# A change to a kernel

A Trainium2 kernel in raw Bass. Each change is traced through the code before it is run; then its result is given, and at the end why.

## The inputs

From the reference program:

~~~python
kernel_name = 'mk_seq_postln_d1_jaxref_r8_44db34'
~~~

The reference program's inputs, by name, type and shape:

~~~text
L0_attn_hidden_states: float32 [2, 1024, 512]
L0_attn_up_w: float32 [128, 512]
L0_attn_gate_w: float32 [128, 512]
L0_attn_local_point: float32 [128]
L0_attn_local_approx_output: float32 [512, 128]
L0_attn_fuse_weight: float32 [512, 128, 6]
L0_attn_discount_factor: float32 [6]
L0_attn_ffn_gate_w: float32 [1248, 512]
L0_attn_ffn_up_w: float32 [1248, 512]
L0_attn_ffn_down_w: float32 [512, 1248]
L0_ffn_c1_w: float32 [16, 512]
L0_ffn_c2_w: float32 [1792, 16]
L0_ffn_w1: float32 [1792, 512]
L0_ffn_w2t: float32 [1792, 512]
~~~

## The kernel

This version passes the check below. Parts that the changes do not touch are left out, as marked.

~~~python
from contextlib import ExitStack, contextmanager
import concourse.bass as bass
from concourse import mybir
F32 = mybir.dt.float32
F16 = mybir.dt.float16
BF16 = mybir.dt.bfloat16
I32 = mybir.dt.int32
U8 = mybir.dt.uint8
ALU = mybir.AluOpType
ACT = mybir.ActivationFunctionType
AX = mybir.AxisListType
P = 128
TOKENS, H, S, G = 2048, 512, 128, 6
F1, F2, RANK, SPARSITY = 1248, 1792, 16, 32
THD, EPS = 2.5, 1e-5
KC = H // P
GT = 512
GROUPS = TOKENS // GT
TPG = GT // P
C1 = -(-F1 // P)
C2 = F2 // P
U1, U2 = C1 // 2, C2 // 2
# ... lines 23 to 35 left out
TERMS = G + 1
RING = 3
XT_AT = W2_AT
FUSE_AT = XT_AT + 2 * KC * GT
UG_AT = FUSE_AT + (TERMS + 1) * H
TERM_AT = UG_AT + KC * 2 * S
UNUSED_AT = TERM_AT + TERMS * GT
# ... lines 43 to 48 left out
PEAK_W1, PEAK_W2 = GROUPS, GROUPS + 1
LOWER = 2.0 ** 34
class Steps:
    def __init__(self, engine, sem):
        self.engine, self.sem, self.base, self.n = engine, sem, 0, 0
    def did(self, instruction):
        instruction.then_inc(self.sem, 1)
        self.n += 1
    def settle(self):
        self.engine.wait_ge(self.sem, self.base + self.n)
# ... lines 59 to 66 left out
def program(nc, x, x_t, ug_t, point, discount, fuse_t, w1_all, c1_rep, c2_rep, w2_all, consts, out):
    ctx = ExitStack()
    with ctx:
        def sb(name, shape, dt):
            return ctx.enter_context(nc.sbuf_tensor(name, shape, dt))
        def sem(name):
            return ctx.enter_context(nc.semaphore(name))
# ... lines 74 to 76 left out
        xs = sb("xs", [P, GROUPS * 2 * KC * GT], F16)
# ... lines 78 to 80 left out
        c1_parts = sb("c1_parts", [P, 2 * KC * P], F16)
# ... lines 82 to 94 left out
        w_part = sc[:, 8:12]
# ... lines 96 to 108 left out
        fuse_scale = small[:, 31:31 + TERMS]
# ... lines 110 to 112 left out
        xt = [words(XT_AT + i * KC * GT, KC * GT) for i in range(2)]
        fuse_raw = [words(FUSE_AT + (m + 1) * H, H) for m in range(TERMS)]
        ug = words(UG_AT, KC * 2 * S)
# ... lines 116 to 118 left out
        def term_part(m, part, a=0, n=GT):
            at = 2 * (TERM_AT + m * GT) + part * GT + a
            return big16[:, at:at + n]
        taylor_sum = [words(UNUSED_AT + t * H, H) for t in range(TPG)]
        term = [work32[:, i * GT:(i + 1) * GT] for i in range(RING)]
        delta, keep, delta_keep = [work32[:, (RING + i) * GT:(RING + i + 1) * GT] for i in range(3)]
# ... lines 125 to 132 left out
        def x_part16(g, part, kc, a=0, n=GT):
            return xs[:, bass.ds(g * (2 * KC * GT) + ((part * KC + kc) * GT + a), n)]
        act32 = [work32[:, j * GT:(j + 1) * GT] for j in range(2)]
        def act_part(pair, j, part, a=0, n=GT):
            return work[:, bass.ds((pair % 2) * (4 * GT) + (4 * GT + (2 * j + part) * GT + a), n)]
        def spare_x(g, a, n):
            return xs[:, g * 2 * KC * GT + a:g * 2 * KC * GT + a + n]
        c2_raw = spare_x(GROUPS - 2, 0, 2 * F2).bitcast(F32)
        c1_raw = spare_x(GROUPS - 1, 0, 2 * KC * P).bitcast(F32)
        c2_round = spare_x(GROUPS - 1, 2 * KC * P, F2).bitcast(BF16)
# ... lines 143 to 145 left out
        z_rest = words(a32 + H, P)
        z_hi = big16[:, a16 + 256:a16 + 384].bitcast(BF16)
        z_mid = big16[:, a16 + 384:a16 + 512].bitcast(BF16)
        z_stack = big16[:, a16 + 512:a16 + 640].bitcast(BF16)
        hit = [big16[:, a16 + 640 + i * PICK_COLS:a16 + 640 + (i + 1) * PICK_COLS] for i in range(2)]
        rank = [big16[:, a16 + 1536 + i * PICK_COLS:a16 + 1536 + (i + 1) * PICK_COLS] for i in range(2)]
        block_max = [words(a32 + H + 1216 + i * 16, PB) for i in range(2)]
        lower16 = words(a32 + H + 1248, P // 2).bitcast(BF16)
        assert a32 + H + 1248 + P // 2 <= W1_AT
        mask_at = 2 * (W1_AT + 5 * W1_SLOT)
        mask = big16[:, mask_at:mask_at + TPG * 2 * P].bitcast(BF16)
        def bank(name):
            return ctx.enter_context(nc.psum_tensor(name, [P, 512], F32))
        pa, pb, pick_a, pick_b = bank("pa"), bank("pb"), bank("pick_a"), bank("pick_b")
        acc = [bank(f"acc{t}") for t in range(TPG)]
        pick_bank = [pick_a, pick_b]
        fuse_in = [sem(f"fuse_in{i}") for i in range(3)]
        vectors_in, const_in, small_in, c2_in = [sem(n) for n in ("vectors_in", "const_in", "small_in", "c2_in")]
        first_in = [sem(f"first_in{kc}") for kc in range(KC)]
        xt_in = [sem("xt_in0"), sem("xt_in1")]
        rows_in = [sem(f"rows_in{g}") for g in range(GROUPS)]
        w1_in = [sem("w1_in0"), sem("w1_in1")]
        w2_in = [sem(f"w2_in{i}") for i in range(5)]
        out_done = sem("out_done")
        u_ready, delta_pre_ready, taylor_ready = sem("u_ready"), sem("delta_pre_ready"), sem("taylor_ready")
        term_used = sem("term_used")
        gate_ready, up_ready, down_ready = sem("gate_ready"), sem("up_ready"), sem("down_ready")
        x1t_ready, z_ready, score_ready = sem("x1t_ready"), sem("z_ready"), sem("score_ready")
        hid_ready, sparse_ready = sem("hid_ready"), sem("sparse_ready")
        factor_ready, fuse_hi, u_copied, xhi_ready = sem("factor_ready"), sem("fuse_hi"), sem("u_copied"), sem("xhi_ready")
        term_hi, c2_cast = sem("term_hi"), sem("c2_cast")
        point_negated = sem("point_negated")
        sum_copied, rows_started = sem("sum_copied"), sem("rows_started")
        silu_ready, act_hi = sem("silu_ready"), sem("act_hi")
        w1_hi, w2_hi = sem("w1_hi"), sem("w2_hi")
        x1_hi, x1t_copied, c1_hi = sem("x1_hi"), sem("x1t_copied"), sem("c1_hi")
        act_lo, peak_ready, term_lo = sem("act_lo"), sem("peak_ready"), sem("term_lo")
        fuse_lo = sem("fuse_lo")
        vstep = sem("vstep")
        delta_ready, terms_ready, banks_added = sem("delta_ready"), sem("terms_ready"), sem("banks_added")
        term_scaled, fuse_scaled, c2_rest = sem("term_scaled"), sem("fuse_scaled"), sem("c2_rest")
        max_part, x_scaled, w_scaled, xlo_ready = sem("max_part"), sem("x_scaled"), sem("w_scaled"), sem("xlo_ready")
        w1_lo, w2_lo, swiglu_ready = sem("w1_lo"), sem("w2_lo"), sem("swiglu_ready")
        x1_ready, x1_lo, z_stacked, score_used = sem("x1_ready"), sem("x1_lo"), sem("z_stacked"), sem("score_used")
        c1_scaled, c1_lo = sem("c1_scaled"), sem("c1_lo")
        f_scaled, t_scaled = sem("f_scaled"), sem("t_scaled")
        c2_stacked, mask_ready, rows_out = sem("c2_stacked"), sem("mask_ready"), sem("rows_out")
        W1_BEFORE = 2
        W1_BEFORE_UP = {(0, 0): (2, 3), (0, 1): (3, 4), (1, 0): (4, 5), (1, 1): (5, 6), (2, 0): (6, 7), (2, 1): (7, 8), (3, 0): (9, 10)}
        W1_AFTER_UP = {(2, 1): (8, 9)}
        W2_PIECES = ((2, 5), (5, 8), (8, 12), (0, 2), (12, C2))
        W2_PLAN = (0, 1, 3, 4, 8, 9, 11, 12, C2)
        N1 = GROUPS * C1
# ... lines 199 to 205 stand in the diff
            return (pb, pick_b)[g % 2]
        def apart(engine, passed):
            engine.sem_inc(passed, 1)
        block = ctx.enter_context(nc.Block())
        @block.sync
        def _(sp):
            for kc in range(KC):
                sp.dma_start(ug[:, kc * 2 * S:(kc + 1) * 2 * S], ug_t[:, kc * 2 * S:(kc + 1) * 2 * S]).then_inc(first_in[kc], 16)
                sp.dma_start(xt[0][:, kc * GT:(kc + 1) * GT], x_t[:, kc, 0:GT]).then_inc(first_in[kc], 16)
            def load_xt(g):
                sp.dma_start(xt[g % 2].rearrange("p (k t) -> p k t", k=KC),
                             x_t[:, :, g * GT:(g + 1) * GT]).then_inc(xt_in[g % 2], 16)
            def load_rows(g):
                sp.dma_start(rows[:, g * TPG:(g + 1) * TPG, :],
                             x[g * GT:(g + 1) * GT, :].rearrange("(t p) m -> p t m", p=P)).then_inc(rows_in[g], 16)
            for dst, src in ((point_sb[:, :], point), (disc_sb[:, :], discount)):
                sp.dma_start(dst, src).then_inc(vectors_in, 16)
# ... lines 223 to 229 stand in the diff
            half = C1 // 2 * W1_SLOT
            def load_w1(i):
                sp.dma_start(w1_raw[:, i * half:(i + 1) * half], w1_all[:, i * half:(i + 1) * half]).then_inc(w1_in[i], 16)
            load_w1(0)
            for g in (2, 3):
                sp.wait_ge(delta_pre_ready, g - 1)
                sp.wait_ge(xlo_ready, g - 1)
                load_xt(g)
                load_rows(g - 1)
            load_w1(1)
            load_rows(3)
            sp.wait_ge(rows_started, GROUPS * TPG)
            for i, (c0, c1) in enumerate(W2_PIECES):
                if c0 == 0:
                    sp.wait_ge(xlo_ready, GROUPS)
                if c1 == C2:
                    sp.wait_ge(w1_lo, 3 * C1)
                sp.dma_start(w2_raw[:, c0 * W2_SLOT:c1 * W2_SLOT], w2_all[:, c0 * W2_SLOT:c1 * W2_SLOT]).then_inc(w2_in[i], 16)
            for g in range(GROUPS - 1):
                sp.wait_ge(rows_out, TPG * (g + 1))
                sp.dma_start(out[g * GT:(g + 1) * GT, :].rearrange("(t p) m -> p t m", p=P),
                             rows[:, g * TPG:(g + 1) * TPG, :]).then_inc(out_done, 16)
            for t in range(TPG):
                tile = (GROUPS - 1) * TPG + t
                sp.wait_ge(rows_out, tile + 1)
                sp.dma_start(out[tile * P:(tile + 1) * P, :], rows[:, tile, :]).then_inc(out_done, 16)
            sp.wait_ge(out_done, 16 * (GROUPS - 1 + TPG))
        @block.tensor
        def _(pe):
            def split_product(dst, weights, g, stop=True):
                apart(pe, tensor_passed)
                for kc in range(KC):
                    for wp, xp in ((0, 0), (0, 1), (1, 0)):
                        mm = nc.tensor.matmul(dst[:, :], weights(wp)(kc * P, P), x_part16(g, xp, kc),
                                              start=(kc == 0 and wp == xp), stop=(stop and kc == KC - 1 and wp == 1))
                return mm
            def second_product(pair, j, weights, first, last, done=None, free=None):
                for t in range(TPG):
                    if free is not None:
                        pe.wait_ge(banks_added, free(t))
                    if t == 0 or free is not None:
                        apart(pe, tensor_passed)
                    for ap, wp in ((0, 0), (0, 1), (1, 0)):
                        mm = nc.tensor.matmul(acc[t][:, :], act_part(pair, j, ap, t * P, P), weights(wp)(0, H),
                                              start=(first and ap == wp), stop=(last and ap == 1))
                    if done is not None:
                        mm.then_inc(done, 1)
            ug_v = ug.rearrange("p (k s) -> p k s", k=KC)
            def peaks(i, parts, dst):
                pe.wait_ge(max_part, PEAK_PARTS[i])
                if i == 0:
                    pe.wait_ge(const_in, 16)
                for c, part in enumerate(parts):
                    mm = nc.tensor.matmul(dst[:, c * P:(c + 1) * P], part.broadcast_to([P, P]), ident32, start=True, stop=True)
                mm.then_inc(peak_ready, 1)
            def group_peaks(g):
                pe.wait_ge(delta_ready, g + 1)
                parts = [x_part[:, g:g + 1], t_part[:, g:g + 1]]
                if g == 1:
# ... lines 289 to 303 stand in the diff
                    if col == 0 and g == 1:
                        group_peaks(0)
            def taylor(g):
                for m in range(TERMS):
                    pe.wait_ge(term_lo, g * TERMS + m + 1)
                    if g == 0:
                        pe.wait_ge(fuse_lo, m + 1)
                    for t in range(TPG):
                        if m == 0 and g:
                            pe.wait_ge(sum_copied, (g - 1) * TPG + t + 1)
                        for tp, fp in ((0, 0), (0, 1), (1, 0)):
                            mm = nc.tensor.matmul(acc[t][:, :], term_part(m, tp, t * P, P), fuse_part(m, fp),
                                                  start=(m == 0 and tp == fp), stop=(m == G and tp == 1))
                        if m == G:
                            mm.then_inc(taylor_ready, 1)
                    if m < G:
                        mm.then_inc(term_used, 1)
                    if g + 1 < GROUPS and m == (4 if g == 2 else G):
                        group_peaks(g + 1)
                    if g == 3 and m == 5:
                        peaks(PEAK_W1, [w_part[:, 0:1]], pick_b)
# ... lines 325 to 329 left out
            def transposes(tile, dst, free):
                pe.wait_ge(x1_lo, tile + 1)
                pe.wait_ge(score_used, free)
                for part in range(2):
                    for kc in range(KC):
                        mm = nc.tensor.transpose(dst[:, :].bitcast(F16)[:, part * H + kc * P:part * H + (kc + 1) * P],
                                                 x1_part[part][:, kc * P:(kc + 1) * P], ident16[:, :])
                mm.then_inc(x1t_ready, 1)
            def z_product(tile, g, t, dst, free):
                pe.wait_ge(score_used, free)
                pe.wait_ge(x1t_copied, tile + 1)
                for kc in range(KC):
                    for wp, xp in ((0, 0), (0, 1), (1, 0)):
                        mm = nc.tensor.matmul(dst[:, 0:P], c1_parts[:, (wp * KC + kc) * P:(wp * KC + kc + 1) * P],
                                              x_part16(g, xp, kc, t * P, P),
                                              start=(kc == 0 and wp == xp), stop=(kc == KC - 1 and wp == 1))
                mm.then_inc(z_ready, 1)
            def scores(tile, k, dst):
# ... lines 348 to 354 stand in the diff
                    if not (start and j == 0):
                        pe.wait_ge(silu_ready, n)
# ... lines 357 to 362 stand in the diff
                        scores(tile, 2 * j, pick_a)
                    if not (start and j == 0):
                        pe.wait_ge(swiglu_ready, n)
                    if converted:
                        pe.wait_ge(w1_lo, 3 * n + 2)
                    split_product(pb, lambda part: w1_part(s, 1, part), g).then_inc(up_ready, 1)
                    if tile is not None:
                        if j == 1:
                            pe.wait_ge(score_used, tile * PICKS + (PICKS + 2))
                        scores(tile, 2 * j + 1, pick_b)
            def down(g, u, kind, tile=None):
                before = g * U1 + u - 1
                for j in range(2):
                    m = before * 2 + j
                    slot = (C1 - 1 - j) - (u - 1) * 2 if kind != "last" else 1 - j
                    pe.wait_ge(act_lo, m + 1)
                    first, last = kind == "first" and j == 0, kind == "last" and j == 1
                    second_product(before, j, lambda part: w1_part(slot, 2, part), first, last,
                                   done=down_ready if last else None,
                                   free=(lambda t: added(1, g - 1, t)) if first else None)
                    if tile is not None:
                        if j == 0:
                            transposes(tile, pick_a, tile * PICKS + 3)
                        else:
                            z_product(tile, g - 1, u - 1, pick_b, tile * PICKS + 4)
            def group1(g):
                def t(u):
                    return (g - 1) * TPG + (u - 1)
                unit1(g, 1)
                down(g, 1, "first", t(1))
                with pe.Fori(2, U1) as u:
                    unit1(g, u, t(u - 1))
                    down(g, u, "middle", t(u))
            pe.wait_ge(xlo_ready, 1)
# ... lines 397 to 405 stand in the diff
                    pe.wait_ge(w1_lo, 3 * 2 * u)
                    down(0, u, "first" if u == 1 else "middle")
            pe.wait_ge(c1_lo, 1)
            pe.wait_ge(c2_stacked, 1)
            pe.wait_ge(xlo_ready, GROUPS)
            unit1(1, 0)
            down(1, 0, "last")
            with pe.Fori(1, GROUPS - 1) as g:
                group1(g)
                unit1(g + 1, 0, g * TPG - 1)
                down(g + 1, 0, "last")
            group1(GROUPS - 1)
            def second2(g, u, kind, after_first):
                before = g * U2 + u - 1
                for j in range(2):
                    c = (u - 1) * 2 + j if kind != "last" else C2 - 2 + j
                    pe.wait_ge(act_lo, N1 + before * 2 + j + 1)
                    first, last = kind == "first" and j == 0, kind == "last" and j == 1
                    second_product(before + GROUPS * U1, j, lambda part: w2_part(c, 1, part), first, last,
# ... lines 425 to 437 left out
            def unit2(g, u, after_first, after_hidden, after_third, kind, start=False, by_tile=False):
# ... lines 439 to 444 left out
                if kind == "phase 1":
                    before = GROUPS * U1 - 1
# ... lines 447 to 470 left out
            def z2(tile):
                return lambda: z_product(tile, GROUPS - 1, tile - (GROUPS - 1) * TPG, pick_b, tile * PICKS + 4)
# ... lines 473 to 493 left out
            for t in range(TPG):
                for j in range(2):
                    for ap, wp in ((0, 0), (0, 1), (1, 0)):
                        mm = nc.tensor.matmul(acc[t][:, :], act_part(before + GROUPS * U1, j, ap, t * P, P),
# ... lines 498 to 500 left out
        def _(act):
            act.wait_ge(vectors_in, 16 * 2)
            act.activation(factor, disc_sb[:, :], ACT.Exp, scale=-1.0).then_inc(factor_ready, 1)
            def fuse_high(m):
                if m:
                    act.wait_ge(fuse_lo, m)
                act.activation(fuse_part(m, 0), fuse_raw[m], ACT.Copy, scale=fuse_scale[:, m:m + 1]).then_inc(fuse_hi, 1)
            def x_hi(g, i):
                act.wait_ge(x_scaled, g + 1)
                act.activation(xs[:, bass.ds(g * (2 * KC * GT), KC * GT)], xt[i], ACT.Copy,
                               scale=x_scale[:, bass.ds(g, 1)]).then_inc(xhi_ready, 1)
# ... lines 512 to 518 left out
            def copy_sums(g):
                for t in range(TPG):
# ... lines 521 to 523 left out
                    act.activation(taylor_sum[t], acc[t][:, :], ACT.Copy, scale=t_inv[:, g:g + 1]).then_inc(sum_copied, 1)
            def terms_high(g):
                act.wait_ge(u_ready, g + 1)
                act.wait_ge(term_scaled, g + 1)
                if g:
                    act.wait_ge(term_lo, g * TERMS + 1 - RING)
                act.activation(term[g * TERMS % RING], u_bank(g)[:, :], ACT.Copy, scale=t_in[:, g:g + 1]).then_inc(u_copied, 1)
                for m in range(TERMS):
                    n = g * TERMS + m
                    if m:
                        act.wait_ge(terms_ready, g * G + m)
                    else:
                        act.wait_ge(u_copied, g + 1)
                    if g and m < G:
                        act.wait_ge(term_used, (g - 1) * G + m + 1)
                    elif g:
                        act.wait_ge(taylor_ready, g * TPG)
                    act.activation(term_part(m, 0), term[n % RING], ACT.Copy).then_inc(term_hi, 1)
                    if g == 0 and m < G:
# ... lines 543 to 550 stand in the diff
                    for k in range(3):
                        if d:
                            act.wait_ge(w1_lo, 3 * (d - 1) + k + 1)
                        act.activation(w1_part(s, k, 0)(0, H), w1_raw[:, s * W1_SLOT + k * H:s * W1_SLOT + (k + 1) * H],
                                       ACT.Copy, scale=w_scale[:, 0:1]).then_inc(w1_hi, 1)
            make_delta(0)
            act.wait_ge(fuse_scaled, 1)
            fuse_high(0)
            terms_high(0)
            make_delta(1)
            x_hi(0, 0)
            copy_sums(0)
            terms_high(1)
            make_delta(2)
            act.wait_ge(c1_scaled, 1)
            act.activation(c1_parts[:, 0:KC * P], c1_raw, ACT.Copy, scale=c1_scale).then_inc(c1_hi, 1)
            act.wait_ge(c2_in, 16)
            act.activation(c2_round, c2_raw, ACT.Copy).then_inc(c2_cast, 1)
# ... lines 569 to 575 left out
            def swiglu(g, u, start=False, tile=None, slots=None):
                pair = g * U1 + u
                for j in range(2):
# ... lines 579 to 584 left out
                    if slots is not None:
# ... lines 586 to 588 left out
                    act.activation(act_part(pair, j, 0), act32[j], ACT.Copy).then_inc(act_hi, 1)
                    if slots is not None:
                        slots(1, j)
                    if tile is not None:
# ... lines 593 to 596 left out
            def x1_high(tile):
                act.wait_ge(x1_ready, tile + 1)
                apart(act, act_passed)
                act.activation(x1_part[0], rows[:, bass.ds(tile, 1), :].rearrange("p a m -> p (a m)"), ACT.Copy,
                               scale=X1_SCALE).then_inc(x1_hi, 1)
            def x1t_copy(g, t, src):
                act.wait_ge(x1t_ready, g * TPG + (t + 1))
                apart(act, act_passed)
                dst = xs[:, bass.ds(g * (2 * KC * GT), 2 * KC * GT)].rearrange("p (k t) -> p k t", k=2 * KC)
                act.activation(dst[:, :, bass.ds(t * P, P)], src[:, :].bitcast(F16).rearrange("p (k t) -> p k t", k=2 * KC),
                               ACT.Copy).then_inc(x1t_copied, 1)
            def w2_high(c0, c1):
                act.wait_ge(w_scaled, 2)
                with act.Fori(c0, c1) as c:
                    for k in range(2):
                        act.wait_ge(w2_lo, c * 2 + (k + 1))
                        apart(act, act_passed)
                        act.activation(w2_part(c, k, 0)(0, H), big32[:, bass.ds(c * W2_SLOT + (W2_AT + W2_SHIFT + k * H), H)],
                                       ACT.Copy, scale=w_scale[:, 1:2]).then_inc(w2_hi, 1)
            def prepare(u):
                def go(at, j):
                    if at == 0:
                        if (u, j) in W1_BEFORE_UP:
                            w1_high(*W1_BEFORE_UP[u, j])
                    elif (u, j) in W1_AFTER_UP:
                        w1_high(*W1_AFTER_UP[u, j])
# ... lines 623 to 633 stand in the diff
                return go
            def prepare_w2(i):
                w2_high(W2_PLAN[i], W2_PLAN[i + 1])
            for u in range(U1):
                swiglu(0, u, start=(u == 0), slots=prepare(u))
            swiglu(1, 0, slots=lambda at, j: prepare_w2(4 + 2 * j + at))
            act.wait_ge(w2_lo, 2 * C2 + 4)
            with act.Fori(1, GROUPS - 1) as g:
                with act.Fori(1, U1) as u:
                    swiglu(g, u, tile=g * TPG + u - (TPG + 1))
                swiglu(g + 1, 0)
            with act.Fori(1, U1) as u:
                swiglu(GROUPS - 1, u, tile=u + (GROUPS - 1) * TPG - (TPG + 1))
            def hidden(g, u, t=None):
                for j in range(2):
                    n = g * C2 + u * 2 + j
# ... lines 650 to 653 left out
                    act.activation(act_part(GROUPS * U1 + g * U2 + u, j, 0), (pa, pb)[j][:, :], ACT.Relu,
                                   scale=HID_SCALE).then_inc(act_hi, 1)
                if t is not None:
# ... lines 657 to 668 left out
        def _(pool):
# ... lines 670 to 672 left out
            def terms_low(g):
                for m in range(TERMS):
                    n = g * TERMS + m
# ... lines 676 to 688 left out
            with pool.Fori(0, GROUPS * (U1 + U2)) as u:
# ... lines 690 to 692 left out
        def _(dve):
# ... lines 694 to 711 left out
            def peaks(i, n, src):
                dve.wait_ge(peak_ready, i + 1)
                step(v.tensor_reduce(peak[:, 0:n], src[:, 0:n * P].rearrange("p (n k) -> p n k", n=n), axis=AX.X, op=ALU.max))
                settle()
# ... lines 716 to 719 left out
            def rest_c2():
                dve.wait_ge(c2_cast, 1)
                v.scalar_tensor_tensor(out=c2_raw, in0=c2_round, scalar=c2_later, in1=c2_raw,
                                       op0=ALU.mult, op1=ALU.add).then_inc(c2_rest, 1)
            def stack_c2():
                dve.wait_ge(c2_cast, 2)
                v.scalar_tensor_tensor(out=c2_stack[:, :], in0=c2_round, scalar=c2_last, in1=c2_raw,
                                       op0=ALU.mult, op1=ALU.add).then_inc(c2_stacked, 1)
# ... lines 728 to 741 left out
            def scale_phase1():
                peaks(PEAK_W1, 1, pick_b)
# ... lines 744 to 753 left out
                step(v.tensor_scalar(down_out, spare, w_inv[:, 0:1], None, ALU.mult))
                settle()
            def fuse_max(i):
                m0, m1 = FUSE_LOADS[i]
                dve.wait_ge(fuse_in[i], 16)
                step(v.tensor_reduce(f_part[:, i:i + 1], words(FUSE_AT + (m0 + 1) * H, (m1 - m0) * H), axis=AX.X, op=ALU.max,
                                     apply_absolute_value=True))
            def scale_fuse():
                dve.wait_ge(factor_ready, 1)
                step(v.tensor_reduce(factor_max, factor, axis=AX.X, op=ALU.max))
                settle()
                step(v.tensor_reduce(f_max, f_part, axis=AX.X, op=ALU.max))
                settle()
                step(v.scalar_tensor_tensor(out=f_max, in0=factor_max, scalar=1.0, in1=f_max, op0=ALU.max, op1=ALU.mult))
                settle()
                power_scales(f_max, f_exp, f_scale, f_inv, f_scaled)
                dve.wait_ge(f_scaled, 1)
# ... lines 771 to 786 stand in the diff
                settle()
                step(v.tensor_scalar(k_two, d_max, THD, 1.0, ALU.min, ALU.max))
                step(v.tensor_tensor(d_two, d_max, d_max, ALU.mult))
                settle()
                step(v.tensor_tensor(k_two, k_two, k_two, ALU.mult))
                step(v.tensor_tensor(d_two, d_two, d_two, ALU.mult))
                settle()
                step(v.scalar_tensor_tensor(out=d_two, in0=d_two, scalar=1.0, in1=k_two, op0=ALU.max, op1=ALU.mult))
                settle()
                step(v.scalar_tensor_tensor(out=d_two, in0=d_two, scalar=f_inv, in1=u_max, op0=ALU.mult, op1=ALU.mult))
                settle()
                v.tensor_copy(t_part[:, g:g + 1], d_two).then_inc(max_part, 1)
                step(v.scalar_tensor_tensor(out=keep, in0=delta, scalar=-THD, in1=delta, op0=ALU.is_ge, op1=ALU.mult))
                settle()
                step(v.scalar_tensor_tensor(out=delta_keep, in0=delta, scalar=THD, in1=keep, op0=ALU.is_le, op1=ALU.mult))
            def scale_terms(g):
                peaks(g, 3 if g == 1 else 2, delta_bank(g))
# ... lines 804 to 806 left out
            def make_terms(g):
                for m in range(1, TERMS):
                    n = g * TERMS + m
# ... lines 810 to 815 left out
                    if m == 5:
                        settle()
                    v.tensor_tensor(term[n % RING], term[(n - 1) % RING], delta_keep if m >= 5 else delta,
                                    ALU.mult).then_inc(terms_ready, 1)
                    if g == 0:
                        fuse_low(m)
                    else:
                        between_terms(g, m)
            def fuse_low(m):
                dve.wait_ge(fuse_hi, m + 1)
                v.scalar_tensor_tensor(out=fuse_part(m, 1), in0=fuse_raw[m], scalar=fuse_scale[:, m:m + 1], in1=fuse_part(m, 0),
                                       op0=ALU.mult, op1=ALU.subtract).then_inc(fuse_lo, 1)
            def between_terms(g, m):
                if g == 1:
                    if m == 2:
                        x_low(1)
                    elif m == 3:
# ... lines 833 to 840 stand in the diff
                dve.wait_ge(xhi_ready, g + 1)
                lo = xs[:, ((g * 2 + 1) * KC) * GT:((g * 2 + 2) * KC) * GT]
                hi = xs[:, (g * 2 * KC) * GT:((g * 2 + 1) * KC) * GT]
                v.scalar_tensor_tensor(out=lo, in0=xt[g % 2], scalar=x_scale[:, g:g + 1], in1=hi,
                                       op0=ALU.mult, op1=ALU.subtract).then_inc(xlo_ready, 1)
            def scale_c1():
                power_scales(peak[:, 2:3], c1_exp, c1_scale, c1_inv, c1_scaled)
            def low_c1():
                dve.wait_ge(c1_hi, 1)
                v.scalar_tensor_tensor(out=c1_parts[:, KC * P:2 * KC * P], in0=c1_raw, scalar=c1_scale,
                                       in1=c1_parts[:, 0:KC * P], op0=ALU.mult, op1=ALU.subtract).then_inc(c1_lo, 1)
            for g in range(GROUPS):
                if g == 0:
                    dve.wait_ge(vectors_in, 16 * 2)
                    v.tensor_scalar(point_sb[:, 0:1], point_sb[:, 0:1], -1.0, None, ALU.mult).then_inc(point_negated, 1)
                    x_max(0)
                    fuse_max(0)
                if g == 1:
                    x_low(0)
                if g >= 2:
# ... lines 861 to 867 stand in the diff
                if g in (1, 2):
                    w1_max(g - 1)
                scale_terms(g)
                power_scales(peak[:, 0:1], x_exp[:, g:g + 1], x_scale[:, g:g + 1], x_inv[:, g:g + 1], x_scaled)
                if g == 0:
                    fuse_low(0)
                make_terms(g)
                if g == 0:
                    x_max(1)
                    small_constants()
                    dve.wait_ge(small_in, 16)
                    v.tensor_reduce(c1_part, c1_raw, axis=AX.X, op=ALU.max, apply_absolute_value=True).then_inc(max_part, 1)
            settle()
            v.tensor_reduce(w_part[:, 0:1], w1_part_max, axis=AX.X, op=ALU.max).then_inc(max_part, 1)
            scale_phase1()
            scale_phase1_sums()
# ... lines 884 to 971 left out
            def w2_peak():
                settle()
                v.tensor_reduce(w_part[:, 2:3], w2_part_max, axis=AX.X, op=ALU.max).then_inc(max_part, 1)
            def scale_phase2():
                peaks(PEAK_W2, 1, pick_b)
                power_scales(peak[:, 0:1], w_exp[:, 1:2], w_scale[:, 1:2], w_inv[:, 1:2], w_scaled)
                settle()
                dve.wait_ge(w_scaled, 2)
                step(v.scalar_tensor_tensor(out=hid_out, in0=w_inv[:, 1:2], scalar=2.0 ** 8, in1=w_inv[:, 1:2],
                                            op0=ALU.mult, op1=ALU.mult))
            for u in range(U1):
                for j in range(2):
                    if (u, j) in W1_BEFORE_UP:
                        w1_low(*W1_BEFORE_UP[u, j])
                    if u == U1 - 1:
                        if j == 0:
                            scale_phase2()
                        w2_low(W2_PLAN[2 * j], W2_PLAN[2 * j + 1])
                    swiglu(0, u, j)
# ... lines 991 to 1001 stand in the diff
                    elif (u, j) == (2, 1):
                        w2_max(1)
                    elif (u, j) == (3, 0):
                        w2_max(2)
                    elif (u, j) == (3, 1):
                        w2_max(3)
                        w2_max(4)
                        w2_peak()
                    if u == U1 - 1:
                        w2_low(W2_PLAN[2 * j + 1], W2_PLAN[2 * j + 2])
            for j in range(2):
                w2_low(W2_PLAN[4 + 2 * j], W2_PLAN[5 + 2 * j])
                swiglu(1, 0, j)
                w2_low(W2_PLAN[5 + 2 * j], W2_PLAN[6 + 2 * j])
            dve.wait_ge(w2_lo, 2 * C2 + 4)
            step(v.tensor_scalar(lower16, ident32, -LOWER, None, ALU.mult))
            def unit1(g, u, tile, nxt=None):
                stack_z(tile, pick_b)
                pick(tile, 0, pick_a)
                swiglu(g, u, 0)
                pick(tile, 1, pick_b)
                if nxt is not None:
                    x1_low(nxt)
                pick(tile, 2, pick_a)
                swiglu(g, u, 1)
                pick(tile, 3, pick_b)
            TILE_STEPS = Z_STEPS + PICKS * PICK_STEPS
            def group1(g):
# ... lines 1030 to 1034 left out
                with steps.loop(2, U1, TILE_STEPS) as u:
                    unit1(g, u, (g - 1) * TPG + (u - 2), (g - 1) * TPG + (u - 1))
            dve.wait_ge(w2_lo, 2 * C2 + 4)
            take(0, down_ready, down_out[:, 0:1])
            with steps.loop(1, GROUPS - 1, NORM_STEPS + TPG * TILE_STEPS) as g:
                group1(g)
                unit1(g + 1, 0, g * TPG - 1)
                take(g, down_ready, down_out[:, bass.ds(g, 1)])
            group1(GROUPS - 1)
            def make_mask(g, u):
                if not (isinstance(g, int) and isinstance(u, int) and g == u == 0):
                    dve.wait_ge(hid_ready, (g * U2 + u) * 2)
                shape = [P, TPG, 2 * BPC, SPARSITY]
                v.tensor_tensor(mask.rearrange("p (t b j) -> p t b j", t=TPG, b=2 * BPC),
                                rev16[:, :].unsqueeze(1).unsqueeze(1).broadcast_to(shape),
                                winner[:, bass.ds(g * TPG, TPG), bass.ds(u * (2 * BPC), 2 * BPC)].unsqueeze(3).broadcast_to(shape),
                                ALU.not_equal).then_inc(mask_ready, 1)
            tile = (GROUPS - 1) * TPG - 1
            settle()
            dve.wait_ge(up_ready, N1)
            make_mask(0, 0)
# ... lines 1056 to 1066 stand in the diff
                        pick(tile - 1, 3, pick_b)
                    x1_low(tile)
                    make_mask(g, 3 * i + 2)
                    stack_z(tile, pick_b)
                    pick(tile, 0, pick_a)
                    make_mask(g, 3 * i + 3)
                    pick(tile, 1, pick_b)
                    pick(tile, 2, pick_a)
                make_mask(g + 1, 0)
                pick(tile, 3, pick_b)
                take(g, sparse_ready, hid_out)
            def norm_phase1():
                moments(GROUPS - 1, 1)
                normalise(GROUPS - 1, x1_ready)
            def norm_phase2(g):
                moments(g, 2)
                normalise(g, rows_out)
# ... lines 1084 to 1086 left out
            for g in (2, 3):
                make_mask(g, 1)
                norm_phase2(g - 1)
                with dve.Fori(2, U2) as u:
                    make_mask(g, u)
                if g == 2:
                    make_mask(3, 0)
# ... lines 1094 to 1098 left out
INPUTS = ["x", "x_t", "ug_t", "point", "discount", "fuse_t", "w1_all", "c1_rep", "c2_rep", "w2_all", "consts"]
# ... lines 1100 to 1110 left out
def kernel(L0_attn_hidden_states, L0_attn_up_w, L0_attn_gate_w, L0_attn_local_point, L0_attn_local_approx_output,
# ... lines 1112 to 1119 left out
    def chunks_first(w):
        return w.reshape(-1, P, KC, P).transpose(3, 0, 2, 1)
# ... lines 1122 to 1131 left out
    arrays = {
        "x": X,
        "x_t": X.T.reshape(KC, P, TOKENS).transpose(1, 0, 2),
        "ug_t": ug.T.reshape(KC, P, 2 * S).transpose(1, 0, 2).reshape(P, -1),
# ... lines 1136 to 1139 left out
        "c1_rep": np.tile(a(L0_ffn_c1_w).T.reshape(KC, P, RANK).transpose(1, 0, 2), (1, 1, COPIES)).reshape(P, -1),
# ... lines 1141 to 1151 left out
~~~

## The check

Each version is built for the chip and then run in the instruction-level simulator with its race detector on. The run must end, and the outputs must be finite and agree with the reference within bounds. A version can fail by a data race, a semaphore race, a deadlock, NaN or inf, wrong values, a read of memory that it has not written, or a refusal by the build. The simulator fills memory that was never written with NaN and refuses most reads of bytes that still belong to an earlier tile.

## Change 1, to the kernel above

~~~diff
--- before.py
+++ after.py
@@ -199,7 +199,7 @@
         def added(phase, g, t):
             return TPG * (1 + GROUPS * phase) + TPG * g + (t + 1)
         act_passed, vector_passed, tensor_passed = sem("act_passed"), sem("vector_passed"), sem("tensor_passed")
-        FUSE_LOADS = ((0, 2), (2, 4), (4, TERMS))
+        FUSE_LOADS = ((0, 3), (3, 6), (6, TERMS))
         def u_bank(g):
             return (pa, pick_a)[g % 2]
         def delta_bank(g):
@@ -223,7 +223,8 @@
             for i, (m0, m1) in enumerate(FUSE_LOADS):
                 sp.dma_start(words(FUSE_AT + (m0 + 1) * H, (m1 - m0) * H), fuse_t[:, m0 * H:m1 * H]).then_inc(fuse_in[i], 16)
             sp.dma_start(const_sb[:, :], consts).then_inc(const_in, 16)
-            load_xt(1)
+            for kc in range(KC):
+                sp.dma_start(xt[1][:, kc * GT:(kc + 1) * GT], x_t[:, kc, GT:2 * GT]).then_inc(first_in[kc], 16)
             sp.dma_start(c1_raw, c1_rep).then_inc(small_in, 16)
             sp.dma_start(c2_raw, c2_rep).then_inc(c2_in, 16)
             load_rows(0)
@@ -289,15 +290,14 @@
                     parts.append(c1_part)
                 peaks(g, parts, delta_bank(g))
             def up_and_delta(g):
-                if g:
-                    pe.wait_ge(xt_in[g % 2], (g + 1) // 2 * 16)
                 if g >= 2:
+                    pe.wait_ge(xt_in[g % 2], 16)
                     pe.wait_ge(u_copied, g - 1)
                     pe.wait_ge(delta_ready, g - 1)
                 for dst, col, done in ((u_bank(g), 0, u_ready), (delta_bank(g), S, delta_pre_ready)):
                     for kc in range(KC):
-                        if g == 0 and col == 0:
-                            pe.wait_ge(first_in[kc], 32)
+                        if g < 2 and col == 0:
+                            pe.wait_ge(first_in[kc], 32 + 16 * g)
                         mm = nc.tensor.matmul(dst[:, :], ug_v[:, kc, col:col + S], xt[g % 2][:, kc * GT:(kc + 1) * GT],
                                               start=(kc == 0), stop=(kc == KC - 1))
                     mm.then_inc(done, 1)
@@ -348,7 +348,7 @@
                 pe.wait_ge(z_stacked, tile + 1)
                 nc.tensor.matmul(dst[:, 0:PICK_COLS], z_stack, c2_stack[:, k * PICK_COLS:(k + 1) * PICK_COLS],
                                  start=True, stop=True).then_inc(score_ready, 1)
-            def unit1(g, u, tile=None, start=False, converted=False):
+            def unit1(g, u, tile=None, start=False, converted=False, after_gate=None):
                 for j in range(2):
                     n = g * C1 + u * 2 + j
                     s = (C1 - 1 - j) - u * 2
@@ -357,6 +357,8 @@
                     if converted:
                         pe.wait_ge(w1_lo, 3 * n + 1)
                     split_product(pa, lambda part: w1_part(s, 0, part), g).then_inc(gate_ready, 1)
+                    if after_gate is not None and j == 0:
+                        after_gate()
                     if tile is not None:
                         if j == 1:
                             pe.wait_ge(score_used, tile * PICKS + (PICKS + 1))
@@ -397,9 +399,8 @@
             pe.wait_ge(u_copied, GROUPS)
             pe.wait_ge(delta_ready, GROUPS)
             for u in range(U1):
-                if u == U1 - 1:
-                    peaks(PEAK_W2, [w_part[:, 2:3]], pick_b)
-                unit1(0, u, start=(u == 0), converted=True)
+                unit1(0, u, start=(u == 0), converted=True,
+                      after_gate=(lambda: peaks(PEAK_W2, [w_part[:, 2:3]], pick_b)) if u == U1 - 1 else None)
                 if u == 1:
                     pe.wait_ge(sum_copied, GROUPS * TPG)
                 if u:
@@ -543,8 +544,14 @@
                         fuse_high(m + 1)
                     if g == 1 and m == 1:
                         x_hi(1, 1)
+                    if g == 3 and m == 1:
+                        act.wait_ge(c2_rest, 1)
+                        act.activation(c2_round, c2_raw, ACT.Copy).then_inc(c2_cast, 1)
                     if g == 3 and m == 2:
                         copy_sums(2)
+                    if g == 3 and m == 4:
+                        act.wait_ge(c2_stacked, 1)
+                        x_hi(2, 0)
             def w1_high(d0, d1):
                 for d in range(d0, d1):
                     s = C1 - 1 - d
@@ -623,11 +630,6 @@
                     elif (u, j) == (0, 0):
                         copy_sums(3)
                     elif (u, j) == (0, 1):
-                        act.wait_ge(c2_rest, 1)
-                        act.activation(c2_round, c2_raw, ACT.Copy).then_inc(c2_cast, 1)
-                    elif (u, j) == (1, 1):
-                        act.wait_ge(c2_stacked, 1)
-                        x_hi(2, 0)
                         x_hi(3, 1)
                     if u == U1 - 1:
                         prepare_w2(2 * j + at)
@@ -771,16 +773,18 @@
                 step(v.tensor_copy(fuse_scale[:, 0:1], f_scale))
                 v.tensor_scalar(fuse_scale[:, 1:TERMS], factor, f_scale, None, ALU.mult).then_inc(fuse_scaled, 1)
             def x_max(g):
-                if g == 0:
+                if g < 2:
                     for kc in range(KC):
-                        dve.wait_ge(first_in[kc], 32)
+                        dve.wait_ge(first_in[kc], 32 + 16 * g)
                 else:
-                    dve.wait_ge(xt_in[g % 2], 16 * ((g + 1) // 2))
+                    dve.wait_ge(xt_in[g % 2], 16)
                 v.tensor_reduce(x_part[:, g:g + 1], xt[g % 2], axis=AX.X, op=ALU.max,
                                 apply_absolute_value=True).then_inc(max_part, 1)
             def measure(g):
                 dve.wait_ge(u_ready, g + 1)
                 step(v.tensor_reduce(u_max, u_bank(g)[:, :], axis=AX.X, op=ALU.max, apply_absolute_value=True))
+                if g == 0:
+                    fuse_max(1)
                 dve.wait_ge(delta_ready, g + 1)
                 step(v.tensor_reduce(d_max, delta, axis=AX.X, op=ALU.max, apply_absolute_value=True))
             def bound_terms(g):
@@ -833,8 +837,12 @@
                         scale_c1()
                     elif m == 6:
                         low_c1()
+                elif g == 2 and m == 2:
+                    rest_c2()
                 elif g == 2 and m == 4:
                     w1_max(2)
+                elif g == 3 and m == 2:
+                    stack_c2()
                 elif g == 3 and m in (3, 4, 5):
                     w1_max(m)
             def x_low(g):
@@ -861,7 +869,6 @@
                     x_max(g)
                 measure(g)
                 if g == 0:
-                    fuse_max(1)
                     fuse_max(2)
                     scale_fuse()
                 bound_terms(g)
@@ -991,11 +998,8 @@
                     if (u, j) in W1_AFTER_UP:
                         w1_low(*W1_AFTER_UP[u, j])
                     if (u, j) == (0, 0):
-                        rest_c2()
+                        x_low(2)
                     elif (u, j) == (1, 0):
-                        stack_c2()
-                    elif (u, j) == (1, 1):
-                        x_low(2)
                         x_low(3)
                     elif (u, j) == (2, 0):
                         w2_max(0)
@@ -1056,11 +1060,13 @@
             stack_z(tile, pick_b)
             for k in range(PICKS):
                 pick(tile, k, pick_bank[k % 2])
+            make_mask(0, 1)
             take(GROUPS - 1, down_ready, down_out[:, GROUPS - 1:GROUPS])
             def picked_units(g, norm):
                 for i in range(2):
                     tile = g * 2 + ((GROUPS - 1) * TPG + i)
-                    make_mask(g, 3 * i + 1)
+                    if g or i:
+                        make_mask(g, 3 * i + 1)
                     if i == 0:
                         norm()
                     else:
~~~

### Trace

1. The hunks, in order:
   - `FUSE_LOADS` becomes (0,3), (3,6), (6,7).
   - SP replaces `load_xt(1)` by four DMAs into `xt[1]`, each adding 16 to `first_in[kc]`.
   - PE `up_and_delta`: groups 0 and 1 wait on `first_in[kc]` for `32 + 16 * g`; groups 2 and 3 wait `xt_in` for 16.
   - `unit1` gains `after_gate`, and `peaks(PEAK_W2, ...)` into `pick_b` moves after the first gate product of u = 4.
   - ACT moves the second `c2_round` cast to g = 3, m = 1, and `x_hi(2, 0)` to g = 3, m = 4. `x_hi(3, 1)` moves to slot (0,1).
   - DVE `x_max` waits like PE, and `fuse_max(1)` moves into `measure(0)`.
   - DVE moves `rest_c2`, `stack_c2`, `x_low(2)` and `x_low(3)` earlier.
   - `make_mask(0, 1)` moves before `take(GROUPS - 1, ...)`.

2. Fuse loads. With H = 512 the three transfers cover terms 0..2, 3..5 and 6, seven in all, contiguous from `FUSE_AT + H`. Each has its own `fuse_in[i]`. `fuse_max(i)` takes its bounds from the same tuple and writes `f_part[:, i:i+1]`. All three precede `scale_fuse`, whose `fuse_scaled` gates `fuse_high(0)`. A later `fuse_high(m)` therefore reads landed data. Closed.

3. Input semaphores, writers. For each kc, SP issues `ug[...]` with `.then_inc(first_in[kc], 16)`, then `xt[0][...]` with the same increment. It then issues two vector loads, three fuse loads and `consts`, and now `xt[1][...]` with `.then_inc(first_in[kc], 16)`. No `sp.wait_ge` stands between the first loop and the new loop. The first SP wait is `sp.wait_ge(delta_pre_ready, g - 1)` at g = 2, after `load_w1(0)`. Three DMAs can thus be in flight on one `first_in[kc]`, totalling 48.

4. Input semaphores, waiters. At g = 0, PE does `pe.wait_ge(first_in[kc], 32)` and DVE `dve.wait_ge(first_in[kc], 32)`. Before the change only two transfers fed that semaphore, so 32 meant both had landed. Question: can the third transfer supply part of the 32 now? Take kc = 3: `ug` gives 16 and `xt[1]` gives some while `xt[0]` has some engine shares outstanding. The value can then be 32 with `xt[0]` incomplete. A mixture such as 16 + 12 + 4 does it.

5. Does issue order on SP exclude that? The Trainium skill's "DMA: Bandwidth & Descriptors" states that completion is not FIFO per issuing engine. It also says that when two DMAs in flight share one semaphore, the later one's early engine completions can fill the count before the earlier has landed. Here the slowest dimension is 128 partitions on both sides, but the sixteen engines still progress independently. The six transfers in between carry other semaphores, and SP waits on none of them. PE holds no other wait covering `xt[0]` or `ug` in the printed lines. So the wait for 32 can be met by different sets of increments.

6. Does group 1 have the fault? Its wait is 48, the whole sum, so it is sound. `xt_in[1]` now receives only the g = 3 load, so 16 is right. `xt_in[0]` receives only g = 2, and 16 matches the old `(2+1)//2*16`. The overwrite of `xt[1]` by g = 3 still waits `delta_pre_ready` 2 and `xlo_ready` 2. Closed; only the g = 0 waits are open.

7. C2 chain. `rest_c2` now runs at DVE g = 2, m = 2 and waits `c2_cast` 1, which ACT posts after `make_delta(2)` and before the terms of group 2. ACT at g = 3, m = 1 waits `c2_rest` 1 and posts `c2_cast` 2. DVE `stack_c2` at g = 3, m = 2 waits for that. ACT's m = 1 needs `terms_ready` 19, already posted by DVE, and `term_used` from group 2. `x_hi(2, 0)` at m = 4 waits `c2_stacked` 1 before overwriting `c2_raw`. No cycle appears in the printed waits.

8. X chain. `x_hi(3, 1)` overwrites the high half of group 3, formerly `c1_raw`. Its last reader is `low_c1`, in DVE g = 1, long before the `x_scaled` 4 that `x_hi` waits for. `c2_round` lies in the low half, written by DVE `x_low(3)` after its wait for `xhi_ready` 4, which ACT posts after its wait for `c2_stacked` 1, and ACT's casts into it were waited for. `x_low(2)` waits `xhi_ready` 3, posted in the group 3 terms. The increment order stays 0, 1, 2, 3. Closed.

9. W2 peak. C1 = 10 gives U1 = 5, so the lambda applies at u = 4, j = 0. Gate n = 8 needs `w1_lo` 25. Chunk 8 is prepared at (2,1), before `scale_phase2` at u = 4, so PE can reach the peaks. `w2_peak` runs at (3,1), before DVE waits for `peak_ready`. No circular wait shows.

10. Mask. `make_mask(0, 1)` waits `hid_ready` 2, the same as before, and only precedes `take`. The skipped call is exactly g = 0, i = 0, so each mask is still made once and in order. The phase-2 PE order around the accumulators is left out, so nothing is concluded against it.

11. Weighing. The later movements close as far as printed. The fault met first is in the opening loads: `wait_ge(first_in[kc], 32)` on PE with 48 of unordered increments outstanding. It lies in the structure of the program whatever the timing, and a race detector is expected to report a semaphore race at that wait, before any value is compared.

Verdict before the run: it fails with a semaphore race (chance of passing: 5 in 100).

### Result

The version failed with a semaphore race.

~~~text
SemaphoreRace: SP (I-66) increments semaphore 107:first_in0 from 32 to 48 and is not ordered after PE (I-110)'s wait for it >= 32, which can be met by SP (I-52) (incremented it to 16), SP (I-53) (incremented it to 32) and also by SP (I-53) (incremented it to 32) and this update: on hardware the wait may pass after either.
~~~

## Trying a fix

Steps 4 and 5 already found it: I-52 and I-53 are the `ug` and `xt[0]` loads, I-66 the `xt[1]` load that takes `first_in0` from 32 to 48, I-110 PE's group 0 wait. Group 1's chunks need their own semaphores; DVE's `x_max` needs the same change.

~~~diff
--- before.py
+++ after.py
@@ -162,5 +162,5 @@
         fuse_in = [sem(f"fuse_in{i}") for i in range(3)]
         vectors_in, const_in, small_in, c2_in = [sem(n) for n in ("vectors_in", "const_in", "small_in", "c2_in")]
-        first_in = [sem(f"first_in{kc}") for kc in range(KC)]
+        first_in = [sem(f"first_in{i}") for i in range(2 * KC)]
         xt_in = [sem("xt_in0"), sem("xt_in1")]
         rows_in = [sem(f"rows_in{g}") for g in range(GROUPS)]
@@ -225,5 +225,5 @@
             sp.dma_start(const_sb[:, :], consts).then_inc(const_in, 16)
             for kc in range(KC):
-                sp.dma_start(xt[1][:, kc * GT:(kc + 1) * GT], x_t[:, kc, GT:2 * GT]).then_inc(first_in[kc], 16)
+                sp.dma_start(xt[1][:, kc * GT:(kc + 1) * GT], x_t[:, kc, GT:2 * GT]).then_inc(first_in[KC + kc], 16)
             sp.dma_start(c1_raw, c1_rep).then_inc(small_in, 16)
             sp.dma_start(c2_raw, c2_rep).then_inc(c2_in, 16)
@@ -298,5 +298,5 @@
                     for kc in range(KC):
                         if g < 2 and col == 0:
-                            pe.wait_ge(first_in[kc], 32 + 16 * g)
+                            pe.wait_ge(first_in[g * KC + kc], 32 - 16 * g)
                         mm = nc.tensor.matmul(dst[:, :], ug_v[:, kc, col:col + S], xt[g % 2][:, kc * GT:(kc + 1) * GT],
                                               start=(kc == 0), stop=(kc == KC - 1))
@@ -776,5 +776,5 @@
                 if g < 2:
                     for kc in range(KC):
-                        dve.wait_ge(first_in[kc], 32 + 16 * g)
+                        dve.wait_ge(first_in[g * KC + kc], 32 - 16 * g)
                 else:
                     dve.wait_ge(xt_in[g % 2], 16)
~~~

Each group 0 semaphore now totals 32 and each group 1 semaphore 16, and every wait asks for the whole total, so no other increment can help to meet it. PE has waited for `ug` in group 0 before group 1 reads it. Four more semaphores fit likely. The main risk is a second fault among the moved C2, X or mask steps, some of whose partners are left out; the printed waits show none. Chance of passing: 87 in 100.

The patched version passed the check.

The run confirms that separate semaphores remove the race; the patched version was not run on a chip. The patch cures the fault: each wait on `first_in` now asks for all the increments its semaphore receives. The chunked loads stay, and no order or overlap is given up; the cost is four more semaphores. The printed lines show no other place to mend. The moved C2, X and mask steps passed together, so none is proven alone.

## Why change 1 failed

The rule comes from the message: an increment not ordered after a wait must not be able to stand in for one that the wait needs. On a chip the matmul could read stale `ug` or `xt[0]`; not run. Before the change `load_xt(1)` used `xt_in[1]`, and the g = 3 load on it followed SP's waits for `delta_pre_ready` 2 and `xlo_ready` 2.

The trace in hindsight. The forecast was right, and steps 3 to 5 decided it. Step 4 took `xt[0]` as the missing load; the message's set leaves out the `ug` load, which is the same fault.

Step 8 is false in "`c2_round` lies in the low half". It starts at 2 * KC * P = 1024 and is 1792 long, so it covers 1024 to 2816, while `x_hi(3, 1)` writes 0 to 2048. ACT's earlier wait for `c2_stacked` 1 protects that overlap.

Step 7's place for the first cast before the terms of group 2 rests on left-out lines. The failing run does not settle steps 7 to 10; the patched version keeps those moves and passes.

To carry over. When a DMA is added to a semaphore that already has waiters, check each older, smaller wait: if the new DMA is ordered neither after that wait nor after the increments that the wait counts, its increments can stand in for a transfer the wait was meant to cover.
